# A change to a kernel

A Trainium2 kernel in raw Bass. Each change is traced through the code before it is run; then its result is given, and at the end why.

## The inputs

The reference program's inputs, by name, type and shape:

~~~text
x: float32 [8, 256, 256]
ctx_768: float32 [8, 120, 192]
L0_xattn_W_proj: float32 [192, 256]
L0_xattn_b_proj: float32 [256]
L0_xattn_g_state: float32 [256]
L0_xattn_beta_state: float32 [256]
L0_xattn_g_input: float32 [256]
L0_xattn_beta_input: float32 [256]
L0_xattn_g_out: float32 [256]
L0_xattn_beta_out: float32 [256]
L0_xattn_W_u: float32 [512, 256]
L0_xattn_b_u: float32 [256]
L0_xattn_W_r: float32 [512, 256]
L0_xattn_b_r: float32 [256]
L0_xattn_W_n: float32 [512, 256]
L0_xattn_b_n: float32 [256]
L1_xattn_ln1_g: float32 [256]
L1_xattn_ln1_b: float32 [256]
L1_xattn_a1_Wq: float32 [256, 1024]
L1_xattn_a1_Wk: float32 [256, 1024]
L1_xattn_a1_Wv: float32 [256, 1024]
L1_xattn_a1_Wo: float32 [1024, 256]
L1_xattn_a1_bo: float32 [256]
L1_xattn_ln2_g: float32 [256]
L1_xattn_ln2_b: float32 [256]
L1_xattn_a2_Wq: float32 [256, 1024]
L1_xattn_a2_Wk: float32 [192, 1024]
L1_xattn_a2_Wv: float32 [192, 1024]
L1_xattn_a2_Wo: float32 [1024, 256]
L1_xattn_a2_bo: float32 [256]
L1_xattn_ln3_g: float32 [256]
L1_xattn_ln3_b: float32 [256]
L1_xattn_ff_Wp: float32 [256, 2048]
L1_xattn_ff_bp: float32 [2048]
L1_xattn_ff_Wo: float32 [1024, 256]
L1_xattn_ff_bo: float32 [256]
~~~

## The kernel

This version passes the check below. Parts that the changes do not touch are left out, as marked.

~~~python
from collections import namedtuple
from contextlib import ExitStack
import concourse.bass as bass
from concourse import mybir
F32 = mybir.dt.float32
F32R = mybir.dt.float32r
ALU = mybir.AluOpType
ACT = mybir.ActivationFunctionType
AX = mybir.AxisListType
B, S, D = 8, 256, 256
SC, DC = 120, 192
HEADS, DH = 16, 64
PAIRS = HEADS // 2
FF = 1024
KT = D // 128
NT = S // 128
EPS = 1e-5
L0B = 2
L0T = L0B * NT
CH = 1024
STAGES = 4
VW = 3 * DH
PCOLS = ["L0_xattn_g_state", "L0_xattn_beta_state", "L0_xattn_g_input", "L0_xattn_beta_input",
         "L0_xattn_b_u", "L0_xattn_b_r", "L0_xattn_b_n", "L0_xattn_b_proj",
         "L1_xattn_ln1_g", "L1_xattn_ln1_b", "L1_xattn_ln2_g", "L1_xattn_ln2_b",
         "L1_xattn_ln3_g", "L1_xattn_ln3_b"]
NPC = KT * len(PCOLS) + 2 * FF // 128
ROWS = ["L0_xattn_b_proj", "L0_xattn_g_out", "L0_xattn_beta_out", "L1_xattn_a1_bo", "L1_xattn_a2_bo", "L1_xattn_ff_bo"]
WSETS = [["L0_xattn_W_proj", "L0_xattn_W_r", "L0_xattn_W_u", "L0_xattn_W_n"],
# ... lines 30 to 32 left out
KTILES = {"L0_xattn_W_proj": 2, "L0_xattn_W_r": 4, "L0_xattn_W_u": 4, "L0_xattn_W_n": 4,
# ... lines 34 to 36 left out
NCOL = {w: D if w.startswith("L0") or w.endswith("Wo") else 2 * FF if w.endswith("Wp") else HEADS * DH for w in KTILES}
WIDTH = {w: KTILES[w] * NCOL[w] for w in KTILES}
WCHUNKS = [-(-sum(WIDTH[w] for w in ws) // CH) for ws in WSETS]
HALF = CH // 2
AT = {"L0_xattn_W_proj": 0, "L0_xattn_W_r": 512, "L0_xattn_W_u": 1536, "L0_xattn_W_n": 2560,
# ... lines 42 to 53 left out
UNITS = [whole(0, c, c * CH) for c in range(4)] \
# ... lines 55 to 62 left out
FFN = Phase(3, 0, "L1_xattn_ln3_g", "L1_xattn_ln3_b", "L1_xattn_ff_bo", "L1_xattn_ff_Wo")
STEPS = 2 * B * PAIRS
def phase_of(b):
    return (A1, A2, FFN)[b // B]
def products_until(b, g):
    if b < B:
        return PAIRS * b + g + 1
    return PAIRS * B + 6 * (b - B) + (2, 2, 3, 3, 5, 5, 6, 6)[g]
def key_product(b, c):
    return PAIRS * B + 6 * (b - B) + (1, 4)[c]
def query_product(b, c):
    return PAIRS * B + 6 * (b - B) + (2, 3, 5, 6)[c]
def value_product(b, c):
    if b < B:
        return 4 * b + (1, 3, 2, 4)[c]
    return 4 * B + 2 * (b - B) + c + 1
def values_until(b, g):
    return value_product(b, g // 4 + (2 if b < B else 0))
def build(nc, x, ctx_p, weights, params, rows, ident_in, x1_dram, x2_dram, x3_dram, out):
    es = ExitStack()
    with es:
        def sb(name, shape, dt=F32, where=es):
            return where.enter_context(nc.sbuf_tensor(name, shape, dt))
        def sem(name):
            return es.enter_context(nc.semaphore(name))
        WH = sb("w_hi", [128, 8 * CH], F32R)
        WL = sb("w_lo", [128, 8 * CH], F32R)
# ... lines 90 to 92 left out
        ident = sb("ident", [128, 128])
# ... lines 94 to 103 left out
        ones = sb("ones", [128, S])
# ... lines 105 to 154 left out
        with ExitStack() as l1:
# ... lines 156 to 162 left out
            with ExitStack() as att:
                qkh = sb("qkT_hi", [128, PAIRS, 2, S], F32R, where=att)
                qkl = sb("qkT_lo", [128, PAIRS, 2, S], F32R, where=att)
                vh = sb("v_hi", [128, NT, PAIRS * VW], F32R, where=att)
                vl = sb("v_lo", [128, NT, PAIRS * VW], F32R, where=att)
                p = sb("p", [128, 2, 2, NT * S], where=att)
                pTh = sb("pT_hi", [128, 2, 2, NT * S], F32R, where=att)
                pTl = sb("pT_lo", [128, 2, 2, NT * S], F32R, where=att)
                negmax = sb("negmax", [128, 2, NT, 2], where=att)
                expsum = sb("expsum", [128, 2, NT, 2], where=att)
                rs = sb("rsum", [128, 2, NT * 2], where=att)
                rsw = sb("rsum_wide", [128, 2, NT, 2 * DH], where=att)
                rT = sb("rsumT", [128, S], where=att)
                of = sb("oT", [128, S], where=att)
                oh = sb("oT_hi", [128, PAIRS, S], F32R, where=att)
                ol = sb("oT_lo", [128, PAIRS, S], F32R, where=att)
                cin = sb("ctx_in", [SC, D], where=att)
# ... lines 180 to 187 left out
        bank = [es.enter_context(nc.psum_tensor(f"bank{i}", [128, 512], F32)) for i in range(8)]
# ... lines 189 to 192 left out
        zeros_ready = sem("zeros_ready")
# ... lines 194 to 203 left out
        y = {n: sem("l1_" + n) for n in (
            "in", "xb", "stats", "rstd", "xhat", "hT", "h_full", "h_hi", "h_split", "out", "stored", "c_in", "cT",
            "cT_hi", "cT_lo", "qk", "qk_hi", "qk_lo", "v", "v_hi", "v_lo", "scores", "negmax", "exp", "rsum",
            "rsum_wide", "pT", "pT_hi", "pT_lo", "o", "rT_copied", "o_norm", "o_hi", "o_lo", "wo", "up", "gelu", "glu",
            "f_hi", "f_lo", "down")}
        NI = B // L0B
        def wcols(name, kt, lo_col, n):
            a = AT[name] + kt * NCOL[name] + lo_col
            return WH[:, a:a + n], WL[:, a:a + n]
        def load_weights(sp, first, last):
            for n in range(first, last):
                if n >= STAGES:
                    sp.wait_ge(w_ready, n - STAGES + 1)
                for i, (c, col) in enumerate(UNITS[n].src):
                    sp.dma_start(stage[:, n % STAGES, i, :], weights[c][:, col:col + HALF]).then_inc(staged[n % STAGES], 16)
        def unit_of(buf, n):
            u = UNITS[n]
            part = buf[:, u.at:u.at + u.width].rearrange("p (a n) -> p a n", a=2)
            return part[:, :, u.half * HALF:(u.half + 1) * HALF]
        def weights_hi(act, n):
            act.wait_ge(staged[n % STAGES], 32 * (n // STAGES + 1))
            src, dst = stage[:, n % STAGES, :, :], unit_of(WH, n)
            if UNITS[n].scaled:
                nc.scalar.mul(dst, src, DH ** -0.5).then_inc(w_hi_ready, 1)
            else:
                nc.scalar.copy(dst, src).then_inc(w_hi_ready, 1)
        def weights_lo(dve, n):
            dve.wait_ge(staged[n % STAGES], 32 * (n // STAGES + 1))
            dve.wait_ge(w_hi_ready, n + 1)
            src, dst, hi = stage[:, n % STAGES, :, :], unit_of(WL, n), unit_of(WH, n).bitcast(F32)
            if UNITS[n].scaled:
                nc.vector.scalar_tensor_tensor(out=dst, in0=src, scalar=DH ** -0.5, in1=hi,
                                               op0=ALU.mult, op1=ALU.subtract).then_inc(w_ready, 1)
            else:
                nc.vector.tensor_tensor(dst, src, hi, ALU.subtract).then_inc(w_ready, 1)
        def v_bank(b, c):
            return bank[7 if b < B or c == 0 else 3]
        def v_rows(b):
            return 128 if b < B else SC
        def v_src(b, c):
            return v_bank(b, c)[0:v_rows(b), :].rearrange("p (g e d) -> p g e d", g=4, e=2)
        def v_dst(buf, b, c):
            half = slice(c % 2 * 4 * VW, (c % 2 + 1) * 4 * VW)
            return buf[0:v_rows(b), c // 2, half].rearrange("p (g s d) -> p g s d", g=4, s=3)[:, :, 0:3:2, :]
        def first_c():
            return bank[4][:, :].rearrange("p (k n) -> p k n", k=KT)[:, :, 0:L0B * SC]
        def first_tokT():
            return bank[4][:, :].rearrange("p (k n) -> p k n", k=KT)[:, :, 0:L0B * SC]
        def c_src():
            return bank[7][:, :].rearrange("p (k n) -> p k n", k=KT)[:, :, 0:SC]
        def k_bank(b, c):
            return bank[3 if c == 1 or b == B else 7]
        def k_src(b, c, e):
            return k_bank(b, c)[e * DH:(e + 1) * DH, 0:4 * SC].rearrange("p (g n) -> p g n", g=4)
        def k_dst(buf, c, e):
            return buf[e * DH:(e + 1) * DH, 4 * c:4 * c + 4, e * SC:(e + 1) * SC]
        def q_bank(b, c):
            return bank[7 if c == 0 and b == B else 3]
        def q_src(b, c):
            return q_bank(b, c)[:, :].rearrange("p (g n) -> p g n", g=2)
        def qk_src():
            return bank[3][:, :].rearrange("p (a n) -> p a n", a=2)
        def score_bank(G, e):
            return bank[(2 * G + e) % 3 if G < STEPS // 2 else G % 3]
# ... lines 268 to 271 left out
        def cols_of(G):
            return S if G < STEPS // 2 else SC
        def apart(engine):
            engine.sem_inc(passed, 1)
# ... lines 276 to 280 left out
            def batches(dram, first, n):
                return dram[bass.ds(first, n), :, :].rearrange("b (t p) d -> p (b t) d", p=128)
# ... lines 283 to 351 left out
        def _(pool):
# ... lines 353 to 359 left out
            def state_scale(it):
                scale_and_shift(rstdx, vx, nmrx, negmx, z["stats"], z["rstd"], it)
# ... lines 362 to 378 left out
            def out_scale(it):
                scale_and_shift(rstd, ve, nmr, negm, z["ostats"], z["orstd"], it)
            def routed_scale(it):
                scale_and_shift(rstd2, ve2, nmr2, negm2, z["rstats"], z["rrstd"], it)
# ... lines 383 to 402 left out
            def inverse_std(b):
                pool.wait_ge(y["stats"], (b + 1) * 3 * NT)
                nc.gpsimd.tensor_tensor(rstd[:, 0:NT], mv[:, 0:NT, 1], neg_half[:, 0:NT], ALU.pow
                                        ).then_inc(y["rstd"], 1)
            def add_bias(b):
                pool.wait_ge(y["in"], (b + 1) * 16)
                if b >= 2:
                    pool.wait_ge(y["out"], b - 1)
                nc.gpsimd.tensor_tensor(xb[:, b % 2, :, :], xin[:, :, :],
                                        row(phase_of(b).bias).unsqueeze(1).broadcast_to([128, NT, D]),
                                        ALU.add).then_inc(y["xb"], 1)
            def widen_sums(G):
                pool.wait_ge(y["rsum"], G + 1)
                nc.gpsimd.tensor_tensor(rsw[:, G % 2, :, :].rearrange("p t (e d) -> p (t e) d", e=2),
                                        rs[:, G % 2, :].unsqueeze(2).broadcast_to([128, NT * 2, DH]),
                                        ones[:, :].rearrange("p (n d) -> p n d", d=DH), ALU.mult
                                        ).then_inc(y["rsum_wide"], 1)
            def split_o(G):
                pool.wait_ge(y["o_norm"], G + 1)
                nc.gpsimd.tensor_tensor(oh[:, G % PAIRS, :], of[:, :], ones[:, :], ALU.mult).then_inc(y["o_hi"], 1)
                pool.wait_ge(y["o_hi"], G + 1)
                nc.gpsimd.tensor_tensor(ol[:, G % PAIRS, :], of[:, :], oh[:, G % PAIRS, :].bitcast(F32),
                                        ALU.subtract).then_inc(y["o_lo"], 1)
            def step(G):
                b, i = divmod(G, PAIRS)
                widen_sums(G)
                if i == 0:
                    inverse_std(b + 1)
                if i == 3:
                    add_bias(b + 1)
                if G >= 1:
                    split_o(G - 1)
# ... lines 435 to 445 left out
        def _(act):
# ... lines 447 to 574 left out
            def round_context(b):
                act.wait_ge(y["cT"], b - B + 1)
                nc.scalar.copy(ch[:, :, :], c_src()).then_inc(y["cT_hi"], 1)
            def softmax_pair(G):
                cols = cols_of(G)
# ... lines 580 to 587 left out
            def round_pT(G):
                r, n = (128, NT * S) if cols_of(G) == S else (SC, S)
                for e in range(2):
                    act.wait_ge(y["pT"], 2 * G + e + 1)
                    nc.scalar.copy(pTh[0:r, G % 2, e, 0:n], bank[4 + e][0:r, 0:n]).then_inc(y["pT_hi"], 1)
            def copy_rT(G):
                act.wait_ge(y["o"], G + 1)
                nc.scalar.copy(rT[:, :], bank[6][:, S:2 * S]).then_inc(y["rT_copied"], 1)
            def round_self(b, g):
                act.wait_ge(y["qk"], products_until(b, g))
                nc.scalar.copy(qkh[:, g, :, :], qk_src()).then_inc(y["qk_hi"], 1)
            def round_keys(b, c):
                act.wait_ge(y["qk"], key_product(b, c))
                for e in range(2):
                    last = nc.scalar.copy(k_dst(kdh, c, e), k_src(b, c, e))
                last.then_inc(y["qk_hi"], 1)
            def round_queries(b, c):
                act.wait_ge(y["qk"], query_product(b, c))
                nc.scalar.copy(qkh[:, 2 * c:2 * c + 2, 0, :], q_src(b, c)).then_inc(y["qk_hi"], 1)
            def round_values(b, c):
                act.wait_ge(y["v"], value_product(b, c))
                nc.scalar.copy(v_dst(vh, b, c), v_src(b, c)).then_inc(y["v_hi"], 1)
            def step_self(G):
                b, i = divmod(G, PAIRS)
                turn = b == B - 1
                if i == 4:
                    round_values(b, 1)
                if i == 5:
                    round_values(b, 3)
                if i == 6:
                    if turn:
                        round_queries(B, 0)
                    else:
                        round_values(b + 1, 0)
                if i == 7:
                    round_values(b + 1, 0 if turn else 2)
                round_pT(G)
                softmax_pair(G + 1)
                if i == 3:
                    prepare(b + 1)
                if i <= 4:
                    round_self(b, i + 3)
                elif not turn:
                    round_self(b + 1, i - 5)
                elif i == 5:
                    round_keys(B, 0)
                elif i == 6:
                    round_queries(B, 1)
                if b == 0 and i in (0, 2, 4):
                    weights_hi(act, 9 + i // 2)
                if turn and i <= 2:
                    weights_hi(act, 12 + i)
                if turn and i >= 5:
                    weights_hi(act, 10 + i)
                if G >= 1:
                    copy_rT(G - 1)
            def step_cross(G):
                b, i = divmod(G, PAIRS)
                more = b + 1 < 2 * B
                if i == 4 and more:
                    round_context(b + 1)
                if i == 5 and more:
                    round_keys(b + 1, 0)
                if i == 6 and more:
                    round_values(b + 1, 0)
                round_pT(G)
                if G + 1 < STEPS:
                    softmax_pair(G + 1)
                if i == 3:
                    prepare(b + 1)
                if i == 0:
                    round_keys(b, 1)
                if i in (1, 2):
                    round_queries(b, i + 1)
                if i == 3:
                    round_values(b, 1)
                if i in (5, 6) and more:
                    round_queries(b + 1, i - 5)
                if b == B and i in (3, 4):
                    act.wait_ge(y["wo"], B)
                    weights_hi(act, 15 + i)
                if not more and i >= 3:
                    weights_hi(act, 17 + i)
                copy_rT(G - 1)
            def feed_forward(b):
                it = b - 2 * B
                for j in range(FF // 128):
                    act.wait_ge(y["up"], it * 8 + j + 1)
                    if 8 * it + j >= 2:
                        act.wait_ge(y["glu"], it * 8 + j - 1)
                    nc.scalar.activation(gl[:, j % 2, :], bank[j % 4][:, S:2 * S], ACT.Gelu,
                                         bias=pp[:, NPC - 8 + j:NPC - 7 + j]).then_inc(y["gelu"], 1)
                    if j >= 1:
                        round_f(it, j - 1)
                    if j == 1 and it == 0:
                        copy_rT(STEPS - 1)
                        weights_hi(act, 25)
                round_f(it, FF // 128 - 1)
                if b + 1 < 3 * B:
                    prepare(b + 1)
            def round_f(it, j):
                act.wait_ge(y["glu"], it * 8 + j + 1)
                if it >= 1:
                    act.wait_ge(y["down"], 8 * (it - 1) + j + 1)
                nc.scalar.copy(fh[:, j, :], fu[:, j % 2, :]).then_inc(y["f_hi"], 1)
            act.wait_ge(z["out"], NI)
            weights_hi(act, 8)
# ... lines 695 to 709 left out
        def _(dve):
# ... lines 711 to 880 left out
            def prepare_stats(b):
                dve.wait_ge(y["in"], 16 * (b + 1))
                statistics(lambda t: xin[:, t, :], mv, NT, y["stats"], b * 3 * NT)
            def prepare_xhat(b):
                dve.wait_ge(y["rstd"], b + 1)
                normalise(lambda t: xhat[:, t, :], lambda t: xin[:, t, :], mv, rstd, NT, y["xhat"])
# ... lines 887 to 896 left out
            def context_low(b):
                dve.wait_ge(y["cT_hi"], b - B + 1)
                nc.vector.tensor_tensor(cl[:, :, :], c_src(), ch[:, :, :].bitcast(F32),
                                        ALU.subtract).then_inc(y["cT_lo"], 1)
# ... lines 901 to 917 left out
            def pT_low(G):
                r, n = (128, NT * S) if cols_of(G) == S else (SC, S)
                for e in range(2):
                    dve.wait_ge(y["pT_hi"], 2 * G + e + 1)
                    nc.vector.tensor_tensor(pTl[0:r, G % 2, e, 0:n], bank[4 + e][0:r, 0:n],
                                            pTh[0:r, G % 2, e, 0:n].bitcast(F32),
                                            ALU.subtract).then_inc(y["pT_lo"], 1)
            def normalise_o(G):
                dve.wait_ge(y["rT_copied"], G + 1)
                if G >= 1:
                    dve.wait_ge(y["o_lo"], G)
                nc.vector.tensor_tensor(of[:, :], bank[6][:, 0:S], rT[:, :], ALU.mult).then_inc(y["o_norm"], 1)
            def residual(b):
                dve.wait_ge(y["xb"], b + 1)
                dve.wait_ge(y["stored"], 16 * (b + 1))
                if b < 2 * B:
                    dve.wait_ge(y["wo"], b + 1)
                else:
                    dve.wait_ge(y["down"], 8 * (b - 2 * B + 1))
                for t in range(NT):
                    acc = bank[7][:, t * D:(t + 1) * D] if b < 2 * B else bank[7 - t][:, 0:D]
                    last = nc.vector.tensor_tensor(xo[:, t, :], acc, xb[:, b % 2, t, :], ALU.add)
                last.then_inc(y["out"], 1)
            def self_low(b, g):
                dve.wait_ge(y["qk_hi"], products_until(b, g))
                nc.vector.tensor_tensor(qkl[:, g, :, :], qk_src(), qkh[:, g, :, :].bitcast(F32),
                                        ALU.subtract).then_inc(y["qk_lo"], 1)
            def keys_low(b, c):
                dve.wait_ge(y["qk_hi"], key_product(b, c))
                for e in range(2):
                    last = nc.vector.tensor_tensor(k_dst(kdl, c, e), k_src(b, c, e), k_dst(kdh, c, e).bitcast(F32),
                                                   ALU.subtract)
                last.then_inc(y["qk_lo"], 1)
            def queries_low(b, c):
                dve.wait_ge(y["qk_hi"], query_product(b, c))
                nc.vector.tensor_tensor(qkl[:, 2 * c:2 * c + 2, 0, :], q_src(b, c),
                                        qkh[:, 2 * c:2 * c + 2, 0, :].bitcast(F32),
                                        ALU.subtract).then_inc(y["qk_lo"], 1)
            def values_low(b, c):
                dve.wait_ge(y["v_hi"], value_product(b, c))
                nc.vector.tensor_tensor(v_dst(vl, b, c), v_src(b, c), v_dst(vh, b, c).bitcast(F32),
                                        ALU.subtract).then_inc(y["v_lo"], 1)
            def step_self(G):
                b, i = divmod(G, PAIRS)
                turn = b == B - 1
                inverse_sums(G)
                row_max(G + 1)
                if i == 2 and b >= 1:
                    residual(b - 1)
                if i == 3:
                    prepare_full(b + 1, 7)
                if i == 4:
                    values_low(b, 1)
                if i == 5:
                    values_low(b, 3)
                if i == 6:
                    if turn:
                        queries_low(B, 0)
                    else:
                        values_low(b + 1, 0)
                if i == 7:
                    values_low(b + 1, 0 if turn else 2)
                pT_low(G)
                if i == 0:
                    prepare_stats(b + 1)
                if i == 1:
                    prepare_xhat(b + 1)
                if i == 3:
                    prepare_lo(b + 1)
                if i <= 4:
                    self_low(b, i + 3)
                elif not turn:
                    self_low(b + 1, i - 5)
                elif i == 5:
                    keys_low(B, 0)
                elif i == 6:
                    queries_low(B, 1)
                if b == 0 and i in (0, 2, 4):
                    weights_lo(dve, 9 + i // 2)
                if turn and i <= 2:
                    weights_lo(dve, 12 + i)
                if turn and i >= 5:
                    weights_lo(dve, 10 + i)
                if turn and i == 4:
                    zero_keys(0, G)
                if G >= 1:
                    normalise_o(G - 1)
            def step_cross(G):
                b, i = divmod(G, PAIRS)
                more = b + 1 < 2 * B
                inverse_sums(G)
                if G + 1 < STEPS:
                    row_max(G + 1)
                if i == 2:
                    residual(b - 1)
                if i == 3:
                    prepare_full(b + 1, 7)
                if i == 4 and more:
                    context_low(b + 1)
                if i == 5 and more:
                    keys_low(b + 1, 0)
                if i == 6 and more:
                    values_low(b + 1, 0)
                pT_low(G)
                if i == 0:
                    prepare_stats(b + 1)
                if i == 1:
                    prepare_xhat(b + 1)
                if i == 3:
                    prepare_lo(b + 1)
                if i == 0:
                    keys_low(b, 1)
                if i in (1, 2):
                    queries_low(b, i + 1)
                if i == 3:
                    values_low(b, 1)
                if i in (5, 6) and more:
                    queries_low(b + 1, i - 5)
                if b == B and i == 0:
                    zero_keys(1, G)
                if b == B and i in (3, 4):
                    weights_lo(dve, 15 + i)
                if not more and i >= 3:
                    weights_lo(dve, 17 + i)
                normalise_o(G - 1)
            def zero_keys(c, read):
                dve.wait_ge(y["scores"], read)
                for k_ in (kdh, kdl):
                    nc.vector.memset(k_[0:DH, 4 * c:4 * c + 4, SC:2 * SC].bitcast(F32), 0.0)
                    last = nc.vector.memset(k_[DH:128, 4 * c:4 * c + 4, 0:SC].bitcast(F32), 0.0)
                last.then_inc(zeros_ready, 1)
            def f_low(it, j):
                dve.wait_ge(y["f_hi"], it * 8 + j + 1)
                nc.vector.tensor_tensor(fl[:, j, :], fu[:, j % 2, :], fh[:, j, :].bitcast(F32),
                                        ALU.subtract).then_inc(y["f_lo"], 1)
            def feed_forward(b):
                it = b - 2 * B
                for j in range(FF // 128):
                    dve.wait_ge(y["gelu"], it * 8 + j + 1)
                    if 8 * it + j >= 2:
                        dve.wait_ge(y["f_lo"], it * 8 + j - 1)
                    nc.vector.scalar_tensor_tensor(out=fu[:, j % 2, :], in0=bank[j % 4][:, 0:S],
                                                   scalar=pp[:, NPC - 16 + j:NPC - 15 + j], in1=gl[:, j % 2, :],
                                                   op0=ALU.add, op1=ALU.mult).then_inc(y["glu"], 1)
                    if j >= 1:
                        f_low(it, j - 1)
                    if it == 0 and j == 1:
                        normalise_o(STEPS - 1)
                        weights_lo(dve, 25)
                    if it == 0 and j == 3:
                        residual(b - 1)
                    if b + 1 < 3 * B:
                        if j == 3:
                            prepare_stats(b + 1)
                        if j == 4:
                            prepare_xhat(b + 1)
                        if j == 7:
                            prepare_full(b + 1, 4)
                f_low(it, FF // 128 - 1)
                if b + 1 < 3 * B:
                    prepare_lo(b + 1)
                residual(b)
            dve.wait_ge(z["out"], NI)
            weights_lo(dve, 8)
            for v_ in (vh, vl):
                for pr in range(PAIRS):
                    last = nc.vector.memset(v_[:, :, pr * VW + DH:pr * VW + 2 * DH].bitcast(F32), 0.0)
            last.then_inc(zeros_ready, 1)
            prepare_stats(0)
            prepare_xhat(0)
            context_low(B)
# ... lines 1089 to 1103 left out
        def _(pe):
            def product(dst, terms):
                n = len(terms)
                for i, ((lh, ll), (rh, rl)) in enumerate(terms):
                    nc.tensor.matmul(dst, lh, rh, start=(i == 0), stop=False)
                    nc.tensor.matmul(dst, lh, rl, start=False, stop=False)
                    last = nc.tensor.matmul(dst, ll, rh, start=False, stop=(i == n - 1))
                return last
# ... lines 1112 to 1272 left out
            def scores(G):
                b, g = divmod(G, PAIRS)
                if 1 <= G < STEPS // 2:
                    pe.wait_ge(y["exp"], 2 * G - 1)
                if G >= STEPS // 2:
                    pe.wait_ge(y["exp"], max(STEPS, 2 * G - 4))
                pe.wait_ge(y["qk_lo"], products_until(b, g))
                if b == B and g in (0, 4):
                    pe.wait_ge(zeros_ready, 2 + g // 4)
                for t in range(NT):
                    tt = slice(t * 128, (t + 1) * 128)
                    if b < B:
                        for n, (lhs, rhs) in enumerate(((qkh, qkh), (qkh, qkl), (qkl, qkh))):
                            for e in range(2):
                                pr = slice(e * DH, (e + 1) * DH)
                                last = nc.tensor.matmul(score_bank(G, e)[:, t * S:(t + 1) * S],
                                                        lhs[pr, g, 0, tt], rhs[pr, g, 1, :],
                                                        start=(n == 0), stop=(n == 2))
                    else:
                        last = product(score_bank(G, 0)[:, t * S:t * S + 2 * SC],
                                       [((qkh[:, g, 0, tt], qkl[:, g, 0, tt]), (kdh[:, g, :], kdl[:, g, :]))])
                last.then_inc(y["scores"], 1)
            def transpose_p(G):
                cols = cols_of(G)
                for e in range(2):
                    pe.wait_ge(y["exp"], 2 * G + e + 1)
                    if G >= 1:
                        pe.wait_ge(y["pT_lo"], 2 * G + e - 1)
                    for t in range(NT):
                        for j in range(NT if cols == S else 1):
                            n = min(cols, 128)
                            last = nc.tensor.transpose(bank[4 + e][0:n, j * S + t * 128:j * S + (t + 1) * 128],
                                                       p[:, G % 2, e, t * cols + j * 128:t * cols + j * 128 + n],
                                                       ident[:, :])
                    last.then_inc(y["pT"], 1)
            def weighted_values(G):
                b, g = divmod(G, PAIRS)
                cols = cols_of(G)
                r = min(cols, 128)
                pe.wait_ge(y["rsum_wide"], G + 1)
                if G == 0:
                    pe.wait_ge(zeros_ready, 1)
                if G >= 1:
                    pe.wait_ge(y["o_norm"], G)
                for t in range(NT):
                    nc.tensor.transpose(bank[6][:, S + t * 128:S + (t + 1) * 128], rsw[:, G % 2, t, :], ident[:, :])
                terms = []
                for e in range(2):
                    for j in range(NT if cols == S else 1):
                        vc = slice(g * VW + e * DH, g * VW + e * DH + 128)
                        pc = slice(j * S, (j + 1) * S)
                        terms.append(((vh[0:r, j, vc], vl[0:r, j, vc]), (pTh[0:r, G % 2, e, pc], pTl[0:r, G % 2, e, pc])))
                pe.wait_ge(y["pT_lo"], 2 * G + 2)
                pe.wait_ge(y["v_lo"], values_until(b, g))
                product(bank[6][:, 0:S], terms).then_inc(y["o"], 1)
            def project_out(b, first, last_g):
                if first == 0:
                    if b == 2 * B - 1:
                        pe.wait_ge(y["h_full"], KT * (b + 2))
                    else:
                        pe.wait_ge(y["v_lo"], values_until(b + 1, 0))
                    if b % B == 0:
                        pe.wait_ge(w_ready, 12 if b == 0 else 20)
                for g in range(first, last_g):
                    pe.wait_ge(y["o_lo"], b * PAIRS + g + 1)
                    for t in range(NT):
                        tt = slice(t * 128, (t + 1) * 128)
                        wh, wl = wcols(phase_of(b).wo, g, 0, D)
                        dst = bank[7][:, t * D:(t + 1) * D]
                        nc.tensor.matmul(dst, oh[:, g, tt], wh, start=(g == 0 and t == 0), stop=False)
                        nc.tensor.matmul(dst, oh[:, g, tt], wl, start=False, stop=False)
                        last = nc.tensor.matmul(dst, ol[:, g, tt], wh, start=False,
                                                stop=(g == PAIRS - 1 and t == NT - 1))
                if last_g == PAIRS:
                    last.then_inc(y["wo"], 1)
            def hidden(b):
                return [(hh[:, b % 2, kt, :], hl[:, b % 2, kt, :]) for kt in range(KT)]
            def project_self(b, g):
                pe.wait_ge(y["h_split"], b + 1)
                if PAIRS * b + g >= 1:
                    pe.wait_ge(y["qk_lo"], PAIRS * b + g)
                if b == 0 and g == 0:
                    pe.wait_ge(w_ready, 8)
                h = hidden(b)
                for i, w in enumerate((A1W + "q", A1W + "k")):
                    last = product(bank[3][:, i * S:(i + 1) * S],
                                   [(wcols(w, kt, g * 128, 128), h[kt]) for kt in range(KT)])
                last.then_inc(y["qk"], 1)
            def project_values(b, c):
                if value_product(b, c) >= 2:
                    pe.wait_ge(y["v_lo"], value_product(b, c) - 1)
                if b < B:
                    pe.wait_ge(y["h_full"], KT * ((b + 2) if c in (1, 3) else (b + 1)))
                    pe.wait_ge(y["h_split"], b + 1)
                    if b == 0 and c < 2:
                        pe.wait_ge(w_ready, 9 + c)
                    tt = slice(c // 2 * 128, (c // 2 + 1) * 128)
                    left = [(hh[:, b % 2, kt, tt], hl[:, b % 2, kt, tt]) for kt in range(KT)]
                else:
                    pe.wait_ge(y["cT_lo"], b - B + 1)
                    pe.wait_ge(y["qk_lo"], (query_product(b, 0) if b == B else key_product(b, 0)) if c == 0
                               else query_product(b, 3))
                    if b == B:
                        pe.wait_ge(w_ready, (13, 18)[c])
                    left = [(ch[:, kt, :], cl[:, kt, :]) for kt in range(KT)]
                name = (A1W if b < B else A2W) + "v"
                product(v_bank(b, c)[0:v_rows(b), :],
                        [(left[kt], wcols(name, kt, c % 2 * 512, 512)) for kt in range(KT)]).then_inc(y["v"], 1)
            def project_keys(b, c):
                pe.wait_ge(y["cT_lo"], b - B + 1)
                if c == 1 or b == B:
                    pe.wait_ge(y["qk_lo"], key_product(b, c) - 1)
                if b == B:
                    pe.wait_ge(w_ready, (14, 16)[c])
                for g in range(4):
                    last = product(k_bank(b, c)[:, g * SC:(g + 1) * SC],
                                   [(wcols(A2W + "k", kt, (4 * c + g) * 128, 128), (ch[:, kt, :], cl[:, kt, :]))
                                    for kt in range(KT)])
                last.then_inc(y["qk"], 1)
            def project_queries(b, c):
                pe.wait_ge(y["h_split"], b + 1)
                if c == 0:
                    pe.wait_ge(y["v_lo"], values_until(b - 1, 7))
                else:
                    pe.wait_ge(y["qk_lo"], query_product(b, c) - 1)
                if b == B and c in (0, 2):
                    pe.wait_ge(w_ready, (15, 0, 17)[c])
# ... lines 1400 to 1404 left out
            def step_self(G):
                b, i = divmod(G, PAIRS)
                turn = b == B - 1
                scores(G + 1)
                transpose_p(G)
                if i <= 4:
                    project_self(b, i + 3)
                elif not turn:
                    project_self(b + 1, i - 5)
                elif i == 5:
                    project_keys(B, 0)
                elif i == 6:
                    project_queries(B, 1)
                if G >= 1:
                    weighted_values(G - 1)
                if i == 0 and b >= 1:
                    project_out(b - 1, 3, 6)
                if i == 1 and b >= 1:
                    project_out(b - 1, 6, 8)
                if i == 2:
                    if b == 0:
                        pe.wait_ge(y["v_lo"], value_product(0, 2))
                    else:
                        pe.wait_ge(y["out"], b)
                    prepare(b + 1, 7)
                if i in (3, 4):
                    project_values(b, 1 if i == 3 else 3)
                if i == 5:
                    if turn:
                        project_queries(B, 0)
                    else:
                        project_values(b + 1, 0)
                if i == 6:
                    project_values(b + 1, 0 if turn else 2)
                if i == 7:
                    project_out(b, 0, 3)
            def step_cross(G):
                b, i = divmod(G, PAIRS)
                more = b + 1 < 2 * B
                if G + 1 < STEPS:
                    scores(G + 1)
                transpose_p(G)
                if i == 0:
                    project_keys(b, 1)
                if i in (1, 2):
                    project_queries(b, i + 1)
                if i == 3:
                    project_values(b, 1)
                if i in (5, 6) and more:
                    project_queries(b + 1, i - 5)
                weighted_values(G - 1)
                if i == 0:
                    project_out(b - 1, 3 if b == B else 5, 6)
                if i == 1:
                    project_out(b - 1, 6, 8)
                if i == 2:
                    pe.wait_ge(y["out"], b)
                    prepare(b + 1, 7)
                if i == 3 and more:
                    pe.wait_ge(y["h_full"], KT * (b + 2))
                    context(b + 1)
                if i == 4 and more:
                    project_keys(b + 1, 0)
                if i == 5 and more:
                    project_values(b + 1, 0)
                if i == 6:
                    project_out(b, 0, 2)
                if i == 7:
                    project_out(b, 2, 5)
            def feed_forward(b):
                it = b - 2 * B
                pe.wait_ge(y["h_split"], b + 1)
                if it == 0:
                    pe.wait_ge(w_ready, 24)
                for j in range(FF // 128):
                    if 8 * it + j >= 4:
                        pe.wait_ge(y["glu"], it * 8 + j - 3)
                    for i in range(2):
                        last = product(bank[j % 4][:, i * S:(i + 1) * S],
                                       [(wcols("L1_xattn_ff_Wp", kt, i * FF + j * 128, 128), hidden(b)[kt])
                                        for kt in range(KT)])
                    last.then_inc(y["up"], 1)
                    if it == 0 and j == 1:
                        weighted_values(STEPS - 1)
                    if j == 3:
                        if it == 0:
                            project_out(b - 1, 5, 8)
                            pe.wait_ge(w_ready, 26)
                        pe.wait_ge(y["out"], b)
                    if j >= 4:
                        down(it, j - 4)
                    if j == 6 and b + 1 < 3 * B:
                        prepare(b + 1, 4)
                for j in range(4, FF // 128):
                    down(it, j)
# ... lines 1500 to 1525 left out
def kernel(**inputs):
# ... lines 1527 to 1558 left out
    aps = [nc.dram_tensor(n, v.shape, _mybir.dt.float32, kind="ExternalInput").ap() for n, v in arrays.items()]
    mid = [nc.dram_tensor(f"x{i}_dram", (B, S, D), _mybir.dt.float32, kind="Internal").ap() for i in (1, 2, 3)]
    out = nc.dram_tensor("out_0_dram", (B, S, D), _mybir.dt.float32, kind="ExternalOutput").ap()
# ... lines 1562 to 1564 left out
~~~

## The check

Each version is built for the chip and then run in the instruction-level simulator with its race detector on. The run must end, and the outputs must be finite and agree with the reference within bounds. A version can fail by a data race, a semaphore race, a deadlock, NaN or inf, wrong values, a read of memory that it has not written, or a refusal by the build. The simulator fills memory that was never written with NaN and refuses most reads of bytes that still belong to an earlier tile.

## Change 1, to the kernel above

~~~diff
--- before.py
+++ after.py
@@ -19,7 +19,7 @@
 L0T = L0B * NT
 CH = 1024
 STAGES = 4
-VW = 3 * DH
+VW = 2 * DH
 PCOLS = ["L0_xattn_g_state", "L0_xattn_beta_state", "L0_xattn_g_input", "L0_xattn_beta_input",
          "L0_xattn_b_u", "L0_xattn_b_r", "L0_xattn_b_n", "L0_xattn_b_proj",
          "L1_xattn_ln1_g", "L1_xattn_ln1_b", "L1_xattn_ln2_g", "L1_xattn_ln2_b",
@@ -163,8 +163,7 @@
             with ExitStack() as att:
                 qkh = sb("qkT_hi", [128, PAIRS, 2, S], F32R, where=att)
                 qkl = sb("qkT_lo", [128, PAIRS, 2, S], F32R, where=att)
-                vh = sb("v_hi", [128, NT, PAIRS * VW], F32R, where=att)
-                vl = sb("v_lo", [128, NT, PAIRS * VW], F32R, where=att)
+                vv = sb("v_hi_lo", [128, NT, HEADS * VW], F32R, where=att)
                 p = sb("p", [128, 2, 2, NT * S], where=att)
                 pTh = sb("pT_hi", [128, 2, 2, NT * S], F32R, where=att)
                 pTl = sb("pT_lo", [128, 2, 2, NT * S], F32R, where=att)
@@ -172,8 +171,10 @@
                 expsum = sb("expsum", [128, 2, NT, 2], where=att)
                 rs = sb("rsum", [128, 2, NT * 2], where=att)
                 rsw = sb("rsum_wide", [128, 2, NT, 2 * DH], where=att)
-                rT = sb("rsumT", [128, S], where=att)
-                of = sb("oT", [128, S], where=att)
+                rT = sb("rsumT", [128, 2, S], where=att)
+                ob = sb("oT_low_values", [128, S], where=att)
+                of = sb("oT", [128, 2, S], where=att)
+                on = sb("oT_scaled", [128, S], where=att)
                 oh = sb("oT_hi", [128, PAIRS, S], F32R, where=att)
                 ol = sb("oT_lo", [128, PAIRS, S], F32R, where=att)
                 cin = sb("ctx_in", [SC, D], where=att)
@@ -204,7 +205,7 @@
         y = {n: sem("l1_" + n) for n in (
             "in", "xb", "stats", "rstd", "xhat", "hT", "h_full", "h_hi", "h_split", "out", "stored", "c_in", "cT",
             "cT_hi", "cT_lo", "qk", "qk_hi", "qk_lo", "v", "v_hi", "v_lo", "scores", "negmax", "exp", "rsum",
-            "rsum_wide", "pT", "pT_hi", "pT_lo", "o", "rT_copied", "o_norm", "o_hi", "o_lo", "wo", "up", "gelu", "glu",
+            "rsum_wide", "rT", "pT", "pT_hi", "pT_lo", "o", "rT_copied", "o_low", "o_sum", "o_norm", "o_hi", "o_lo", "wo", "up", "gelu", "glu",
             "f_hi", "f_lo", "down")}
         NI = B // L0B
         def wcols(name, kt, lo_col, n):
@@ -242,9 +243,10 @@
             return 128 if b < B else SC
         def v_src(b, c):
             return v_bank(b, c)[0:v_rows(b), :].rearrange("p (g e d) -> p g e d", g=4, e=2)
-        def v_dst(buf, b, c):
-            half = slice(c % 2 * 4 * VW, (c % 2 + 1) * 4 * VW)
-            return buf[0:v_rows(b), c // 2, half].rearrange("p (g s d) -> p g s d", g=4, s=3)[:, :, 0:3:2, :]
+        def v_dst(b, c, low):
+            part = vv[0:v_rows(b), c // 2, c % 2 * 4 * 2 * VW:(c % 2 + 1) * 4 * 2 * VW]
+            part = part.rearrange("p (g s d) -> p g s d", g=4, s=4)
+            return part[:, :, 1:3, :] if low else part[:, :, 0:4:3, :]
         def first_c():
             return bank[4][:, :].rearrange("p (k n) -> p k n", k=KT)[:, :, 0:L0B * SC]
         def first_tokT():
@@ -418,10 +420,15 @@
                                         ones[:, :].rearrange("p (n d) -> p n d", d=DH), ALU.mult
                                         ).then_inc(y["rsum_wide"], 1)
             def split_o(G):
+                pool.wait_ge(y["o_sum"], G + 1)
+                pool.wait_ge(y["rT_copied"], G + 1)
+                if G >= 1:
+                    pool.wait_ge(y["o_lo"], G)
+                nc.gpsimd.tensor_tensor(on[:, :], of[:, G % 2, :], rT[:, G % 2, :], ALU.mult).then_inc(y["o_norm"], 1)
                 pool.wait_ge(y["o_norm"], G + 1)
-                nc.gpsimd.tensor_tensor(oh[:, G % PAIRS, :], of[:, :], ones[:, :], ALU.mult).then_inc(y["o_hi"], 1)
+                nc.gpsimd.tensor_tensor(oh[:, G % PAIRS, :], on[:, :], ones[:, :], ALU.mult).then_inc(y["o_hi"], 1)
                 pool.wait_ge(y["o_hi"], G + 1)
-                nc.gpsimd.tensor_tensor(ol[:, G % PAIRS, :], of[:, :], oh[:, G % PAIRS, :].bitcast(F32),
+                nc.gpsimd.tensor_tensor(ol[:, G % PAIRS, :], on[:, :], oh[:, G % PAIRS, :].bitcast(F32),
                                         ALU.subtract).then_inc(y["o_lo"], 1)
             def step(G):
                 b, i = divmod(G, PAIRS)
@@ -591,8 +598,14 @@
                     act.wait_ge(y["pT"], 2 * G + e + 1)
                     nc.scalar.copy(pTh[0:r, G % 2, e, 0:n], bank[4 + e][0:r, 0:n]).then_inc(y["pT_hi"], 1)
             def copy_rT(G):
+                act.wait_ge(y["rT"], G + 1)
+                if G >= 2:
+                    act.wait_ge(y["o_norm"], G - 1)
+                nc.scalar.copy(rT[:, G % 2, :], bank[3][:, 0:S]).then_inc(y["rT_copied"], 1)
+            def copy_low_values(G):
                 act.wait_ge(y["o"], G + 1)
-                nc.scalar.copy(rT[:, :], bank[6][:, S:2 * S]).then_inc(y["rT_copied"], 1)
+                nc.scalar.copy(ob[0:DH, :], bank[6][DH:128, 0:S])
+                nc.scalar.copy(ob[DH:128, :], bank[6][0:DH, S:2 * S]).then_inc(y["o_low"], 1)
             def round_self(b, g):
                 act.wait_ge(y["qk"], products_until(b, g))
                 nc.scalar.copy(qkh[:, g, :, :], qk_src()).then_inc(y["qk_hi"], 1)
@@ -606,10 +619,12 @@
                 nc.scalar.copy(qkh[:, 2 * c:2 * c + 2, 0, :], q_src(b, c)).then_inc(y["qk_hi"], 1)
             def round_values(b, c):
                 act.wait_ge(y["v"], value_product(b, c))
-                nc.scalar.copy(v_dst(vh, b, c), v_src(b, c)).then_inc(y["v_hi"], 1)
+                nc.scalar.copy(v_dst(b, c, False), v_src(b, c)).then_inc(y["v_hi"], 1)
             def step_self(G):
                 b, i = divmod(G, PAIRS)
                 turn = b == B - 1
+                if G >= 1:
+                    copy_rT(G - 1)
                 if i == 4:
                     round_values(b, 1)
                 if i == 5:
@@ -640,10 +655,11 @@
                 if turn and i >= 5:
                     weights_hi(act, 10 + i)
                 if G >= 1:
-                    copy_rT(G - 1)
+                    copy_low_values(G - 1)
             def step_cross(G):
                 b, i = divmod(G, PAIRS)
                 more = b + 1 < 2 * B
+                copy_rT(G - 1)
                 if i == 4 and more:
                     round_context(b + 1)
                 if i == 5 and more:
@@ -668,9 +684,11 @@
                     weights_hi(act, 15 + i)
                 if not more and i >= 3:
                     weights_hi(act, 17 + i)
-                copy_rT(G - 1)
+                copy_low_values(G - 1)
             def feed_forward(b):
                 it = b - 2 * B
+                if it == 0:
+                    copy_rT(STEPS - 1)
                 for j in range(FF // 128):
                     act.wait_ge(y["up"], it * 8 + j + 1)
                     if 8 * it + j >= 2:
@@ -680,7 +698,7 @@
                     if j >= 1:
                         round_f(it, j - 1)
                     if j == 1 and it == 0:
-                        copy_rT(STEPS - 1)
+                        copy_low_values(STEPS - 1)
                         weights_hi(act, 25)
                 round_f(it, FF // 128 - 1)
                 if b + 1 < 3 * B:
@@ -922,11 +940,13 @@
                     nc.vector.tensor_tensor(pTl[0:r, G % 2, e, 0:n], bank[4 + e][0:r, 0:n],
                                             pTh[0:r, G % 2, e, 0:n].bitcast(F32),
                                             ALU.subtract).then_inc(y["pT_lo"], 1)
-            def normalise_o(G):
-                dve.wait_ge(y["rT_copied"], G + 1)
-                if G >= 1:
-                    dve.wait_ge(y["o_lo"], G)
-                nc.vector.tensor_tensor(of[:, :], bank[6][:, 0:S], rT[:, :], ALU.mult).then_inc(y["o_norm"], 1)
+            def add_low_values(G):
+                dve.wait_ge(y["o_low"], G + 1)
+                if G >= 2:
+                    dve.wait_ge(y["o_norm"], G - 1)
+                nc.vector.tensor_tensor(of[0:DH, G % 2, :], bank[6][0:DH, 0:S], ob[0:DH, :], ALU.add)
+                nc.vector.tensor_tensor(of[DH:128, G % 2, :], bank[6][DH:128, S:2 * S], ob[DH:128, :], ALU.add
+                                        ).then_inc(y["o_sum"], 1)
             def residual(b):
                 dve.wait_ge(y["xb"], b + 1)
                 dve.wait_ge(y["stored"], 16 * (b + 1))
@@ -955,7 +975,7 @@
                                         ALU.subtract).then_inc(y["qk_lo"], 1)
             def values_low(b, c):
                 dve.wait_ge(y["v_hi"], value_product(b, c))
-                nc.vector.tensor_tensor(v_dst(vl, b, c), v_src(b, c), v_dst(vh, b, c).bitcast(F32),
+                nc.vector.tensor_tensor(v_dst(b, c, True), v_src(b, c), v_dst(b, c, False).bitcast(F32),
                                         ALU.subtract).then_inc(y["v_lo"], 1)
             def step_self(G):
                 b, i = divmod(G, PAIRS)
@@ -1001,7 +1021,7 @@
                 if turn and i == 4:
                     zero_keys(0, G)
                 if G >= 1:
-                    normalise_o(G - 1)
+                    add_low_values(G - 1)
             def step_cross(G):
                 b, i = divmod(G, PAIRS)
                 more = b + 1 < 2 * B
@@ -1039,7 +1059,7 @@
                     weights_lo(dve, 15 + i)
                 if not more and i >= 3:
                     weights_lo(dve, 17 + i)
-                normalise_o(G - 1)
+                add_low_values(G - 1)
             def zero_keys(c, read):
                 dve.wait_ge(y["scores"], read)
                 for k_ in (kdh, kdl):
@@ -1062,7 +1082,7 @@
                     if j >= 1:
                         f_low(it, j - 1)
                     if it == 0 and j == 1:
-                        normalise_o(STEPS - 1)
+                        add_low_values(STEPS - 1)
                         weights_lo(dve, 25)
                     if it == 0 and j == 3:
                         residual(b - 1)
@@ -1079,10 +1099,6 @@
                 residual(b)
             dve.wait_ge(z["out"], NI)
             weights_lo(dve, 8)
-            for v_ in (vh, vl):
-                for pr in range(PAIRS):
-                    last = nc.vector.memset(v_[:, :, pr * VW + DH:pr * VW + 2 * DH].bitcast(F32), 0.0)
-            last.then_inc(zeros_ready, 1)
             prepare_stats(0)
             prepare_xhat(0)
             context_low(B)
@@ -1278,7 +1294,7 @@
                     pe.wait_ge(y["exp"], max(STEPS, 2 * G - 4))
                 pe.wait_ge(y["qk_lo"], products_until(b, g))
                 if b == B and g in (0, 4):
-                    pe.wait_ge(zeros_ready, 2 + g // 4)
+                    pe.wait_ge(zeros_ready, 1 + g // 4)
                 for t in range(NT):
                     tt = slice(t * 128, (t + 1) * 128)
                     if b < B:
@@ -1305,26 +1321,27 @@
                                                        p[:, G % 2, e, t * cols + j * 128:t * cols + j * 128 + n],
                                                        ident[:, :])
                     last.then_inc(y["pT"], 1)
+            def transpose_sums(G):
+                pe.wait_ge(y["rsum_wide"], G + 1)
+                for t in range(NT):
+                    last = nc.tensor.transpose(bank[3][:, t * 128:(t + 1) * 128], rsw[:, G % 2, t, :], ident[:, :])
+                last.then_inc(y["rT"], 1)
             def weighted_values(G):
                 b, g = divmod(G, PAIRS)
                 cols = cols_of(G)
-                r = min(cols, 128)
-                pe.wait_ge(y["rsum_wide"], G + 1)
-                if G == 0:
-                    pe.wait_ge(zeros_ready, 1)
+                r, tiles = min(cols, 128), NT if cols == S else 1
                 if G >= 1:
-                    pe.wait_ge(y["o_norm"], G)
-                for t in range(NT):
-                    nc.tensor.transpose(bank[6][:, S + t * 128:S + (t + 1) * 128], rsw[:, G % 2, t, :], ident[:, :])
-                terms = []
-                for e in range(2):
-                    for j in range(NT if cols == S else 1):
-                        vc = slice(g * VW + e * DH, g * VW + e * DH + 128)
-                        pc = slice(j * S, (j + 1) * S)
-                        terms.append(((vh[0:r, j, vc], vl[0:r, j, vc]), (pTh[0:r, G % 2, e, pc], pTl[0:r, G % 2, e, pc])))
+                    pe.wait_ge(y["o_sum"], G)
                 pe.wait_ge(y["pT_lo"], 2 * G + 2)
                 pe.wait_ge(y["v_lo"], values_until(b, g))
-                product(bank[6][:, 0:S], terms).then_inc(y["o"], 1)
+                for e in range(2):
+                    dst = bank[6][:, e * S:(e + 1) * S]
+                    for j in range(tiles):
+                        vs = vv[0:r, j, (2 * g + e) * VW:(2 * g + e + 1) * VW]
+                        pc = slice(j * S, (j + 1) * S)
+                        nc.tensor.matmul(dst, vs, pTh[0:r, G % 2, e, pc], start=(j == 0), stop=False)
+                        last = nc.tensor.matmul(dst, vs, pTl[0:r, G % 2, e, pc], start=False, stop=(j == tiles - 1))
+                last.then_inc(y["o"], 1)
             def project_out(b, first, last_g):
                 if first == 0:
                     if b == 2 * B - 1:
@@ -1407,6 +1424,8 @@
                 turn = b == B - 1
                 scores(G + 1)
                 transpose_p(G)
+                if G >= 1:
+                    pe.wait_ge(y["rT_copied"], G)
                 if i <= 4:
                     project_self(b, i + 3)
                 elif not turn:
@@ -1438,12 +1457,20 @@
                     project_values(b + 1, 0 if turn else 2)
                 if i == 7:
                     project_out(b, 0, 3)
+                if i <= 4:
+                    pe.wait_ge(y["qk_lo"], products_until(b, i + 3))
+                elif not turn:
+                    pe.wait_ge(y["qk_lo"], products_until(b + 1, i - 5))
+                elif i <= 6:
+                    pe.wait_ge(y["qk_lo"], key_product(B, 0) if i == 5 else query_product(B, 1))
+                transpose_sums(G)
             def step_cross(G):
                 b, i = divmod(G, PAIRS)
                 more = b + 1 < 2 * B
                 if G + 1 < STEPS:
                     scores(G + 1)
                 transpose_p(G)
+                pe.wait_ge(y["rT_copied"], G)
                 if i == 0:
                     project_keys(b, 1)
                 if i in (1, 2):
@@ -1471,6 +1498,15 @@
                     project_out(b, 0, 2)
                 if i == 7:
                     project_out(b, 2, 5)
+                if i == 0:
+                    pe.wait_ge(y["qk_lo"], key_product(b, 1))
+                if i in (1, 2):
+                    pe.wait_ge(y["qk_lo"], query_product(b, i + 1))
+                if i == 3:
+                    pe.wait_ge(y["v_lo"], value_product(b, 1))
+                if i in (5, 6) and more:
+                    pe.wait_ge(y["qk_lo"], query_product(b + 1, i - 5))
+                transpose_sums(G)
             def feed_forward(b):
                 it = b - 2 * B
                 pe.wait_ge(y["h_split"], b + 1)
@@ -1479,6 +1515,8 @@
                 for j in range(FF // 128):
                     if 8 * it + j >= 4:
                         pe.wait_ge(y["glu"], it * 8 + j - 3)
+                    if it == 0 and j == 3:
+                        pe.wait_ge(y["rT_copied"], STEPS)
                     for i in range(2):
                         last = product(bank[j % 4][:, i * S:(i + 1) * S],
                                        [(wcols("L1_xattn_ff_Wp", kt, i * FF + j * 128, 128), hidden(b)[kt])
~~~

### Trace

1. Hunks in diff order.
- `VW` 192 → 128. `vh`, `vl` become `vv`, [128, NT, 2048].
- `rT` and `of` get two slots. `ob` and `on` are new.
- Semaphores `rT`, `o_low`, `o_sum` are new. `v_dst(b, c, low)` uses four 64-column slots per pair.
- Pool: `split_o` multiplies into `on` and increments `o_norm`.
- ACT: `copy_rT` reads bank 3 at step start. `copy_low_values` reads bank 6 at step end.
- DVE: `normalise_o` becomes `add_low_values`. The V memset is gone.
- PE: `zeros_ready` thresholds drop by one. `transpose_sums` writes bank 3, `weighted_values` fills both halves of bank 6, and waits on `rT_copied`, `qk_lo` and `v_lo` are added.

2. Space. The old V buffers took 2·12288 = 24576 B per partition; `vv` takes 2·2048·4 = 16384. `rT`, `of`, `ob`, `on` add 1024 each, 4096 in all. The net is 4096 B less, so space cannot run out through these lines.

3. V layout. The half slice starts at `c % 2 * 1024` and has 1024 columns = 4·4·64. High uses `0:4:3`, slots 0 and 3; low uses `1:3`, slots 1 and 2. The even head is therefore hi|lo and the odd head lo|hi. For g=7, e=1 the matmul slice is 1920:2048, in bounds. All four slots are written before the `v_lo` wait passes. Self attention waits on c=2 or 3, whose counts cover c=0 or 1. Cross reads rows 0:120 and j=0 only, as `v_rows` and `c // 2` write them. No old zero gap is read.

4. Arithmetic. For e=0, rows 0:64 of bank 6 columns 0:256 hold the high sum and rows 64:128 the low sum. For e=1, columns 256:512 have them swapped. `ob[0:DH]` takes `bank[6][DH:128, 0:S]` and `ob[DH:128]` takes `bank[6][0:DH, S:2 * S]`. The adds pair them with the right high rows. Both `pTh` and `pTl` multiply the hi and lo values, so the result adds the small lo·lo term. `rT` rows 0:64 belong to e=0 and 64:128 to e=1, which matches `of`.

5. Does `start=(j == 0)` at e=1 damage e=0? The Trainium skill's PSUM page says the first flag clears written-bits over the bank but not data. The e=0 group has finished by then, so its sums stay.

6. Operands. ACT and DVE may read PSUM; Pool multiplies only SBUF tensors, `of`, `rT` and `on` among them. The ACT copies move between partition starts 64 and 0, with 64 rows each. The DVE adds have one PSUM and one SBUF input, so the hazard of two SBUF inputs in different quadrants does not arise.

7. Bank 6 order. PE increments `o`; ACT waits `o >= G+1` and increments `o_low`; DVE waits that and increments `o_sum`; PE's next product waits `o_sum >= G`. No two engines overlap there. `ob` has one slot: ACT overwrites it for G only after `o` of G, and PE issued that after `o_sum` of G-1. That closes its WAR.

8. Bank 3, who else uses it? At G=0 PE projects (0,3), waits `qk_lo >= 4`, then transposes sums. At G=1 it waits `rT_copied >= 1` before projecting (0,4). At a middle trip, G=20 (b=2, i=4), it projects (2,7), waits for 24, then transposes.
- Turn, b=7: i=5 keys(B,0) in bank 3, wait 65; queries(B,0) use bank 7. i=6 queries(B,1), wait 67. i=7 has no bank 3 product.
- Cross: i=0 keys 1, i=1,2 queries 2 and 3, i=3 values 1, i=5,6 next queries; each has a matching wait. At i=4 the next keys use bank 7.
- Feed-forward j=3 waits `rT_copied >= 128`.
Score banks are 0 to 2. Every overwrite of bank 3 is covered.

9. Can the end-of-step waits deadlock? DVE's product of step G follows `row_max(G + 1)` and `pT_low(G)`, whose PE parts are issued first in step G. Of the DVE pieces ahead of it, these come from earlier PE steps: `residual` at i=2 from `project_out` at i=1, `prepare_full` at i=3 from `prepare` at i=2, `values_low` at i=4 from i=3. At turn i=6 `round_queries(B, 0)` uses the i=5 product. ACT's `copy_rT(G - 1)` at step start needs the transpose ending PE step G-1. ACT reached there after `copy_low_values(G - 2)`, fed by PE step G-1. No cycle appears.

10. Pool. `split_o(G)` waits `o_sum` and `rT_copied` at G+1; both arrive by step G+1. `on` is protected by `o_lo >= G`. Slots of `rT` and `of` are reused at G after `o_norm >= G-1`, meaning G-2 has been read. At the end `add_low_values(127)` needs `o_norm >= 126`, from `split_o(125)`. The final Pool calls are left out; they previously needed the DVE result at the same j=1 point.

11. Old transitive waits. `rsw[G % 2]` is rewritten after `rsum` of G. DVE reached that through `o_low` of G-2, and `o` of G-2 follows the transposes of G-2 on PE. That also covers `rs`. `oh` is rewritten after `o_sum`, hence after `o` and the earlier projections. Down products in bank 6 follow `o_lo >= 128` through `project_out`, which implies both readers finished.

12. `zeros_ready`. The memset's increment is gone; `zero_keys(0, ...)` gives 1 at step 60 and `zero_keys(1, ...)` gives 2 at step 64. `scores(64)` waits 1 in step 63; `scores(68)` waits 2 in step 67. The counts agree. The memset's `z["out"]` wait remains in front of `weights_lo(dve, 8)`.

13. Shifted addresses after the V buffers could meet older layer data through `cin`, whose load is in `load_context`, left out. No printed line shows a conflict, so it stays a residual risk.

14. Forecast: no fault was found. The riskiest new access is `transpose_sums` into bank 3, shared with the projections that write bank 3. It is closed by the `qk_lo`/`v_lo` waits before it and `pe.wait_ge(y["rT_copied"], G)` after it. The version is expected to pass.

Verdict before the run: it passes the check (chance of passing: 87 in 100).

### Result

The version passed the check. It also gave the right result on a Trainium2 chip.

## Why change 1 passed

A near version failed with a data race:

~~~text
PsumBankConflict: PSUM bank conflict (core 0): PE WRITE(bank3) and the earlier Activation READ(bank3) both use PSUM bank 3, partitions 0-31, and nothing orders them: the earlier instruction is Activation instruction #1533 and engine PE is only synchronized with Activation instructions through #1532.
Prior Instruction I-4531 : ACT TensorCopy wait:S[l1_o_norm]>=126 out=[dt.float32@rsumT_set+256:[[512, 128], [1, 256]]] in=[dt.float32@bank3_set:[[512, 128], [1, 256]]]  update:S[l1_rT_copied]++1
[cut]
~~~

From that version to this one:

~~~diff
--- before.py
+++ after.py
@@ -1516,4 +1516,6 @@
                     if 8 * it + j >= 4:
                         pe.wait_ge(y["glu"], it * 8 + j - 3)
+                    if it == 0 and j == 3:
+                        pe.wait_ge(y["rT_copied"], STEPS)
                     for i in range(2):
                         last = product(bank[j % 4][:, i * S:(i + 1) * S],
~~~

The change moves the transposed softmax sums into bank 3. `transpose_sums(G)` ends each PE step there, and ACT's `copy_rT(G)` reads the bank at the start of its next step. Every later PE write to bank 3 therefore has to wait for that copy.

In the attention steps the waits on `y["rT_copied"]` after `transpose_p(G)` do this. The last copy, `copy_rT(STEPS - 1)`, falls in `feed_forward`, where products cycle through `bank[j % 4]` and j = 3 is the first to write bank 3. The `glu` wait starts only at `8 * it + j >= 4`, so only `pe.wait_ge(y["rT_copied"], STEPS)` orders that write, with STEPS = 128.

The near version lacks exactly this wait. Its message names an ACT read of `bank3` into `rsumT` at offset 256 that waits `l1_o_norm` >= 126. That is `copy_rT(127)`: slot 127 % 2 = 1, threshold G-1 = 126. PE was synchronised only through #1532, one short. #1532 is likely the second copy of `copy_low_values(126)`, reached through `o_sum >= 127` in `weighted_values(127)`.

The rule comes from the message: a write and a read of one bank on two engines need an order. The Trainium skill's PSUM page says the same for one bank and quadrant.

The trace in hindsight. The forecast was right. Step 8 decided it: it lists the bank 3 users and closes the feed-forward one with "Feed-forward j=3 waits `rT_copied >= 128`", which is the line the near version lacks. The recounts hold: 24576 B against 16384 B plus 4096 B, the V slice 1920:2048, products 4, 24, 65 and 67, `zeros_ready` 1 and 2, and `o_norm >= 126` from `split_o(125)`.

Step 10 rested on the left-out final Pool calls, step 11 in part on the left-out `down`, and step 13 on the left-out `load_context`. The simulator pass settles these for the checker. The chip run gave the right result, which does not by itself prove the absence of a race.

To carry over. When a change gives a PSUM bank a new reader on another engine, list every later write to that bank, including the first rotation of the next phase (`bank[j % 4]` at j = 3), and find the wait on the last read for each.
